# A change to a kernel

A Trainium2 kernel in Tile for eight cores. Each change is traced through the code before it is run; then its result is given, and at the end why.

## The inputs

From the reference program:

~~~python
kernel_name = 'mk_early_fusion_d1_tok_img1024_r4_20f143'
~~~

The reference program's inputs, by name, type and shape, before any split over the cores:

~~~text
x: bfloat16 [16, 256, 64, 2]
txt: bfloat16 [16, 128, 256]
L0_tok_log_dt: bfloat16 [256]
L0_tok_inv_A_real: bfloat16 [256, 64]
L0_tok_A_imag: bfloat16 [256, 64]
L0_tok_B_ri: bfloat16 [256, 64, 2]
L0_attn_rby: bfloat16 [3]
L0_attn_Wq: bfloat16 [256, 256]
L0_attn_bq: bfloat16 [256]
L0_attn_Wk: bfloat16 [256, 256]
L0_attn_bk: bfloat16 [256]
L0_attn_Wv: bfloat16 [256, 256]
L0_attn_bv: bfloat16 [256]
L0_attn_Wo: bfloat16 [256, 256]
L0_attn_bo: bfloat16 [256]
L0_attn_ln_gamma: bfloat16 [256]
L0_attn_ln_beta: bfloat16 [256]
L0_ffn_shared_up: bfloat16 [2, 128, 256]
L0_ffn_shared_down: bfloat16 [2, 256, 128]
L0_ffn_routed_up: bfloat16 [16, 128, 256]
L0_ffn_routed_down: bfloat16 [16, 256, 128]
L0_ffn_router_w: bfloat16 [16, 256]
~~~

## The kernel

This version passes the check below.

~~~python
import math
from contextlib import nullcontext
import numpy as np
import concourse.bass as bass
import concourse.tile as tile
from concourse import mybir
from concourse.masks import make_identity
F32 = mybir.dt.float32
BF = mybir.dt.bfloat16
ACT = mybir.ActivationFunctionType
ALU = mybir.AluOpType
AX = mybir.AxisListType
ALL = ("core_a", "core_b", "hbm")
GROUPS = [list(range(8))]
S = 384
def input_shard_spec():
    return {
        "x": (None, ALL, None, None),
        "txt": (ALL, None, None),
        "L0_tok_log_dt": (ALL,),
        "L0_tok_inv_A_real": (ALL, None),
        "L0_tok_A_imag": (ALL, None),
        "L0_tok_B_ri": (ALL, None, None),
    }
def _pos_table():
    pos = np.zeros((128, 3), np.float64)
    p = np.arange(128)
    pos[:, 0] = 2 * p
    pos[:, 1] = 2 * p + 1
    pos[:, 2] = 256 + p
    i_even = np.arange(0, 256, 2, dtype=np.float64)
    den = np.power(10000.0, 2.0 * i_even / 256)
    t = pos[:, :, None] / den[None, None, :] / (2 * math.pi)
    return t.astype(np.float32)
MROW = np.zeros((128, 4), np.float32)
MROW[:, 0] = np.where(np.arange(128) % 32 >= 16, 0.0, -3e38)
MROW[:, 1] = np.where(np.arange(128) % 32 >= 16, -3.3, 1.65)
MROW[:, 2] = np.where(np.arange(128) % 32 == 16, 0.0, 1.0)
MROW[:, 3] = np.where(np.arange(128) % 32 == 16, -1.0, 0.0)
def kernel(tc, ins, outs):
    nc = tc.nc
    out = outs[0]
    with (
        tc.sbuf_pool(name="const", bufs=1) as cp,
        tc.sbuf_pool(name="small", bufs=6) as sp,
        tc.psum_pool(name="ps", bufs=2) as pp,
    ):
        with tc.sbuf_pool(name="early", bufs=1) as ep:
            st = _early(tc, nc, ins, cp, ep, pp)
        with tc.sbuf_pool(name="work", bufs=2, reuse_waits="tile") as wp:
            _late(tc, nc, out, cp, sp, wp, pp, st)
def _early(tc, nc, ins, cp, ep, pp):
    V, A, G, T = nc.vector, nc.scalar, nc.gpsimd, nc.tensor
    def ps2(dtype=F32):
        if dtype == F32:
            return pp.tile([128, 2, 512], F32, tag="s", name="pss")
        return pp.tile([128, 2, 1024], BF, tag="s", name="psz")
    def psc(dtype=F32):
        if dtype == F32:
            return pp.tile([128, 512], F32, tag="c", name="psc")
        return pp.tile([128, 1024], BF, tag="c", name="psd")
    def ps(dtype=F32):
        if dtype == F32:
            return pp.tile([128, 512], F32, tag="a", name="psa")
        return pp.tile([128, 1024], BF, tag="a", name="psb")
    idb = cp.tile([128, 128], BF, name="idb")
    make_identity(nc, idb[:])
    prm = ep.tile([16, 2, 128], BF, name="prm")
    nc.sync.dma_start(out=prm[:, 0, :], in_=ins["L0_tok_inv_A_real"][:, :].rearrange("(g h) n -> g (h n)", h=2))
    ldt = ep.tile([16, 2], BF, name="ldt")
    nc.sync.dma_start(out=ldt[:], in_=ins["L0_tok_log_dt"][:].rearrange("(g h) -> g h", h=2))
    nc.sync.dma_start(out=prm[:, 1, :], in_=ins["L0_tok_A_imag"][:, :].rearrange("(g h) n -> g (h n)", h=2))
    bri = ep.tile([16, 128, 2], BF, name="bri")
    nc.sync.dma_start(out=bri[:], in_=ins["L0_tok_B_ri"][:, :, :].rearrange("(g h) n r -> g (h n) r", h=2))
    rby = cp.tile([128, 3], BF, name="rby")
    nc.sync.dma_start(out=rby[:], in_=ins["L0_attn_rby"][:].partition_broadcast(128))
    ctn = ep.tile([128, 4, 128], BF, name="ctn")
    nc.sync.dma_start(out=ctn[:], in_=ins["x"][:, :, :, :].rearrange("c (m f) n r -> (c m) f (n r)", f=4))
    t0 = ep.tile([128, 3, 128], F32, name="t0")
    post = nc.inline_tensor(_pos_table(), name="postab")
    nc.sync.dma_start(out=t0[:], in_=post[:, :, :])
    wrm = cp.tile([1, 2], F32, name="wrm")
    V.memset(wrm[:], 0.0)
    A.activation(wrm[:], wrm[:], ACT.Exp)
    wn = {}
    for nm in ("Wq", "Wk", "Wv", "Wo"):
        w = ep.tile([128, 2, 256], BF, name="n" + nm)
        nc.sync.dma_start(out=w[:], in_=ins["L0_attn_" + nm][:, :].rearrange("(o p) i -> p o i", p=128))
        wn[nm] = w
    bqn = ep.tile([8, 32], BF, name="bqn")
    nc.sync.dma_start(out=bqn[:], in_=ins["L0_attn_bq"][:].rearrange("(o d) -> o d", o=8))
    msk = cp.tile([128, 4], F32, name="msk")
    mskd = nc.inline_tensor(MROW, name="mskd")
    nc.sync.dma_start(out=msk[:], in_=mskd[:, :])
    txt = cp.tile([128, 2, 256], BF, name="txt")
    nc.sync.dma_start(out=txt[:], in_=ins["txt"][:, :, :].rearrange("b p d -> p b d"))
    bc = {}
    for nm in ("bv", "bo", "ln_gamma", "ln_beta"):
        w = cp.tile([128, 256], BF, name="c" + nm)
        nc.sync.dma_start(out=w[:], in_=ins["L0_attn_" + nm][:].partition_broadcast(128))
        bc[nm] = w
    rwn = ep.tile([16, 256], BF, name="rwn")
    nc.sync.dma_start(out=rwn[:], in_=ins["L0_ffn_router_w"][:, :])
    wbuf = cp.tile([128, 9216], BF, name="wbuf")
    upn = wbuf[:, 0:4608].rearrange("p (e f) -> p e f", f=256)
    dnn = wbuf[:, 4608:9216].rearrange("p (e u f) -> p e u f", u=2, f=128)
    nc.sync.dma_start(out=upn[:, 0:2, :], in_=ins["L0_ffn_shared_up"][:, :, :].rearrange("r e h -> e r h"))
    nc.sync.dma_start(out=dnn[:, 0:2, :, :], in_=ins["L0_ffn_shared_down"][:, :, :].rearrange("r (p u) e -> p r u e", u=2))
    ruv = ins["L0_ffn_routed_up"][:, :, :].rearrange("r e h -> e r h")
    rdv = ins["L0_ffn_routed_down"][:, :, :].rearrange("r (p u) e -> p r u e", u=2)
    for q in range(4):
        nc.sync.dma_start(out=upn[:, 2 + 4 * q : 6 + 4 * q, :], in_=ruv[:, 4 * q : 4 * q + 4, :])
        nc.sync.dma_start(out=dnn[:, 2 + 4 * q : 6 + 4 * q, :, :], in_=rdv[:, 4 * q : 4 * q + 4, :, :])
    scl = cp.tile([128, 8], F32, name="scl")
    V.tensor_scalar(scl[:, 0:1], rby[:, 2:3], 0.1 * math.sin(2.0 * math.pi * 0.25), 1.0, ALU.mult, ALU.add)
    V.reciprocal(scl[:, 0:1], scl[:, 0:1])
    V.memset(scl[:, 6:7], 0.25)
    ang = ep.tile([128, 3, 256], F32, name="ang")
    pe = cp.tile([128, 3, 256], F32, name="pe")
    ldb = ep.tile([16, 2, 64], BF, name="ldb")
    V.tensor_copy(ldb[:], ldt[:].unsqueeze(2).to_broadcast([16, 2, 64]))
    pkp = ps2(BF)
    pin = [prm[:, 0, :], ldb[:].rearrange("g h n -> g (h n)"), prm[:, 1, :], bri[:, :, 0], bri[:, :, 1]]
    for i, ap in enumerate(pin):
        T.transpose(pkp[:, 0, 16 * i : 16 * i + 16], ap, idb[0:16, 0:16])
    pv = pkp[:, 0, 0:80].rearrange("p (a g) -> p a g", g=16)
    ex = ep.tile([128, 2, 16], F32, name="ex")
    A.activation(ex[:], pv[:, 0:2, :], ACT.Exp)
    B2 = ep.tile([128, 2, 16], F32, name="B2")
    b2i = A.mul(B2[:], pv[:, 3:5, :], 2.0)
    with tc.issue_after(b2i.ins):
        A.activation(ang[:, :, 0::2], t0[:], ACT.Identity, scale=scl[:, 0:1])
        A.activation(ang[:, :, 1::2], t0[:], ACT.Identity, scale=scl[:, 0:1], bias=scl[:, 6:7])
    BIG = 12582912.0
    G.tensor_scalar(pe[:], ang[:], BIG, BIG, ALU.add, ALU.subtract)
    G.tensor_sub(ang[:], ang[:], pe[:])
    P = ep.tile([128, 2, 17, 16], F32, name="P")
    U = ep.tile([128, 2, 16], F32, name="U")
    sq = ep.tile([128, 2, 16], F32, name="sq")
    V.scalar_tensor_tensor(U[:, 0, :], ex[:, 0, :], -0.5, ex[:, 1, :], ALU.mult, ALU.mult)
    V.scalar_tensor_tensor(U[:, 1, :], pv[:, 2, :], 0.5, ex[:, 1, :], ALU.mult, ALU.mult)
    V.tensor_mul(sq[:], U[:], U[:])
    V.tensor_add(sq[:, 0, :], sq[:, 0, :], sq[:, 1, :])
    V.scalar_tensor_tensor(sq[:, 1, :], U[:, 0, :], -2.0, sq[:, 0, :], ALU.mult, ALU.add)
    V.tensor_scalar(sq[:, 1, :], sq[:, 1, :], 1.0, None, ALU.add)
    V.tensor_scalar(sq[:, 0, :], sq[:, 0, :], -1.0, 1.0, ALU.mult, ALU.add)
    V.reciprocal(sq[:, 1, :], sq[:, 1, :])
    V.tensor_mul(P[:, 0, 1, :], sq[:, 0, :], sq[:, 1, :])
    V.scalar_tensor_tensor(P[:, 1, 1, :], U[:, 1, :], 2.0, sq[:, 1, :], ALU.mult, ALU.mult)
    ctp = ps2(BF)
    cv = ctp[:].rearrange("p a f -> p (a f)")[:, 0:512].rearrange("p (r u f) -> p r u f", r=2, u=2)
    for r in range(2):
        for u in range(2):
            for h in range(2):
                T.transpose(cv[64 * h : 64 * h + 64, r, u, :], ctn[:, u * 2 + h, r::2], idb[:])
    ct = ep.tile([128, 16, 2, 16], BF, name="ct")
    for r in range(2):
        A.mul(
            ct[:, :, r, :].rearrange("p (m u) c -> p u m c", u=2),
            cv[:, r].rearrange("p u (c m) -> p u m c", c=16),
            1.0 - 2.0 * r,
        )
    Yb = ep.tile([128, 16, 2, 2, 4, 16], BF, name="Yb")
    G1 = ep.tile([128, 4, 16], F32, name="G1")
    G2 = ep.tile([128, 4, 2, 16], F32, name="G2")
    def products(eng, a, t):
        if t == 0:
            in1 = G1[:, a, :].unsqueeze(2).unsqueeze(3).to_broadcast([128, 16, 2, 16])
        else:
            in1 = G2[:, a].rearrange("p r g -> p g r").unsqueeze(3).to_broadcast([128, 16, 2, 16])
        return eng.tensor_mul(Yb[:, :, t, :, a, :], ct[:], in1)
    G.tensor_copy(G1[:, 0, :], B2[:, 0, :])
    G.tensor_copy(G2[:, 0, 1, :], B2[:, 1, :])
    G.tensor_scalar(G2[:, 0, 0, :], B2[:, 1, :], -1.0, None, ALU.mult)
    products(G, 0, 0)
    products(G, 0, 1)
    Pb = ep.tile([128, 2, 64, 16], BF, name="Pb")
    V.memset(Pb[:, 0, 0:1, :], 1.0)
    V.memset(Pb[:, 1, 0:1, :], 0.0)
    m1 = ep.tile([128, 2, 16, 16], F32, name="m1")
    m2 = ep.tile([128, 2, 16, 16], F32, name="m2")
    def level(k):
        n = 1 << k
        src = P[:, :, 1 : n + 1, :]
        zr = P[:, 0:1, n : n + 1, :].to_broadcast([128, 2, n, 16])
        zi = P[:, 1:2, n : n + 1, :].to_broadcast([128, 2, n, 16])
        V.tensor_mul(m1[:, :, 0:n, :], src, zr)
        V.tensor_mul(m2[:, :, 0:n, :], src, zi)
        dst = (P if n < 16 else Pb)[:, :, n + 1 : 2 * n + 1, :]
        V.tensor_sub(dst[:, 0], m1[:, 0, 0:n, :], m2[:, 1, 0:n, :])
        V.tensor_add(dst[:, 1], m1[:, 1, 0:n, :], m2[:, 0, 0:n, :])
    for k in range(4):
        level(k)
    pbc = A.copy(Pb[:, :, 1:17, :], P[:, :, 1:17, :])
    pebo = cp.tile([128, 3, 256], F32, name="pebo")
    upT = cp.tile([128, 18, 2, 128], BF, name="upT")
    dnT = cp.tile([128, 18, 256], BF, name="dnT")
    def expert_weights(e0, eng=None):
        cpy = A.copy if eng is None else eng.tensor_copy
        for src, dst in ((upn, upT), (dnn, dnT)):
            p = psc(BF)
            for e in range(2):
                for i in range(2):
                    sv = src[:, e0 + e, i * 128 : i * 128 + 128] if src is upn else src[:, e0 + e, i, :]
                    T.transpose(p[:, (e * 2 + i) * 128 : (e * 2 + i + 1) * 128], sv, idb[:])
            if src is upn:
                r = cpy(dst[:, e0 : e0 + 2].rearrange("p e i f -> p (e i f)"), p[:, 0:512])
            else:
                r = cpy(
                    dst[:, e0 : e0 + 2].rearrange("p e (q u) -> p e u q", u=2),
                    p[:, 0:512].rearrange("p (e u q) -> p e u q", e=2, u=2),
                )
        return r
    with tc.issue_after(pbc.ins):
        for e0 in range(0, 12, 2):
            pbc = expert_weights(e0)
    ZZ = ep.tile([128, 4, 2, 16], F32, name="ZZ")
    zt = ep.tile([128, 2, 3, 2, 16], F32, name="zt")
    def zsq(o, z):
        q = zt[:, 0, 0]
        V.tensor_mul(q, z, z)
        V.scalar_tensor_tensor(o[:, 1, :], z[:, 0, :], 2.0, z[:, 1, :], ALU.mult, ALU.mult)
        V.tensor_sub(o[:, 0, :], q[:, 0, :], q[:, 1, :])
    def zmul(o, z, w, n):
        a, b_ = zt[:, 0, 0:n], zt[:, 1, 0:n]
        V.tensor_mul(a, z, w[:, 0:1, :].unsqueeze(1).to_broadcast([128, n, 2, 16]))
        V.tensor_mul(b_, z, w[:, 1:2, :].unsqueeze(1).to_broadcast([128, n, 2, 16]))
        V.tensor_sub(o[0], a[:, :, 0, :], b_[:, :, 1, :])
        V.tensor_add(o[1], a[:, :, 1, :], b_[:, :, 0, :])
    zsq(ZZ[:, 0], P[:, :, 16, :])
    zsq(ZZ[:, 1], ZZ[:, 0])
    zsq(ZZ[:, 2], ZZ[:, 1])
    zmul((ZZ[:, 3:4, 0, :], ZZ[:, 3:4, 1, :]), ZZ[:, 1:2], ZZ[:, 2], 1)
    zmul((G1[:, 1:4, :], G2[:, 1:4, 1, :]), ZZ[:, 1:4], B2[:], 3)
    V.tensor_scalar(G2[:, 1:4, 0, :], G2[:, 1:4, 1, :], -1.0, None, ALU.mult)
    z32 = ep.tile([128, 2, 16], BF, name="z32")
    V.tensor_copy(z32[:], ZZ[:, 0])
    level(4)
    b1 = ep.tile([128, 2, 31, 16], BF, name="b1")
    b2 = ep.tile([128, 2, 31, 16], BF, name="b2")
    V.tensor_mul(b1[:], Pb[:, :, 1:32, :], z32[:, 0:1, :].unsqueeze(2).to_broadcast([128, 2, 31, 16]))
    V.tensor_mul(b2[:], Pb[:, :, 1:32, :], z32[:, 1:2, :].unsqueeze(2).to_broadcast([128, 2, 31, 16]))
    V.tensor_sub(Pb[:, 0, 33:64], b1[:, 0], b2[:, 1])
    V.tensor_add(Pb[:, 1, 33:64], b1[:, 1], b2[:, 0])
    products(G, 1, 0)
    products(V, 2, 0)
    products(V, 3, 0)
    products(G, 1, 1)
    products(V, 2, 1)
    last = products(V, 3, 1)
    Ks = [ep.tile([128, 16, 64], BF, name="Ks%d" % h) for h in range(2)]
    kps = [[ps2()[:, 0, :], ps2()[:, 0, :]], [psc()[:], psc()[:]]]
    for t in range(2):
        for u in range(2):
            kv = [k.rearrange("p (g b) -> p g b", b=64) for k in kps[u]]
            for g in range(8):
                for q, (t_, r, w) in enumerate(((0, 0, 0), (0, 1, 1), (1, 1, 0), (1, 0, 1))):
                    if t_ != t:
                        continue
                    for h in range(2):
                        r0 = 64 * h
                        lmm = T.matmul(
                            kv[h][r0 : r0 + 64, g, :],
                            lhsT=Yb[r0 : r0 + 64, 8 * u + g, t, r].rearrange("p a c -> p (a c)"),
                            rhs=Pb[r0 : r0 + 64, w, :, 8 * u + g],
                            start=(q == 0 and g == 0),
                            stop=(q == 3),
                            skip_group_check=True,
                        )
            if t == 1:
                ksa = A.copy(Ks[0][0:64, 8 * u : 8 * u + 8], kv[0][0:64])
                ksv = V.tensor_copy(Ks[1][64:128, 8 * u : 8 * u + 8], kv[1][64:128])
    ksq = pbc
    with tc.issue_after(ksa.ins):
        sn = A.activation(pe[:], ang[:], ACT.Sin, scale=6.283185)
    with tc.issue_after(sn.ins):
        A.activation(wrm[:], wrm[:], ACT.Exp)
    with tc.issue_after(lmm.ins):
        for e0 in range(12, 18, 2):
            expert_weights(e0, V)
        p = ps2()
        for k in range(10):
            T.matmul(
                p[:, k % 2, :], lhsT=idb[:], rhs=upT[:, 0:2].rearrange("p e i f -> p (e i f)"), start=True, stop=True, skip_group_check=True
            )
    hk = cp.tile([128, 2, 2, 256], BF, name="hk")
    with tc.collective(replica_groups=GROUPS, shared_outs=[hk[:]], sems=1) as cc:
        tot = 0
        for c2 in range(2):
            for h in range(2):
                tot += cc.remote_dma_broadcast_einops(
                    hk[:, c2, h, :],
                    Ks[h][64 * h + c2 : 64 * h + 64 : 2].rearrange("p g b -> p (g b)"),
                    remote_sem=cc.sems[0],
                    rearrange="R (a S) (g b) -> S (R g) (a b)",
                    sizes={"a": 4, "g": 16, "b": 64},
                ) or 16
        cc.wait_inc(cc.sems[0], tot, acquire=[hk[:]])
    with tc.issue_after(last.ins):
        V.tensor_scalar(scl[:, 1:2], rby[:, 0:1], 0.1, 1.0, ALU.mult, ALU.add)
        V.tensor_scalar(scl[:, 4:5], rby[:, 1:2], 1e-6, 1e-5, ALU.mult, ALU.add)
        V.scalar_tensor_tensor(scl[:, 2:3], rby[:, 1:2], 0.05, scl[:, 1:2], ALU.mult, ALU.add)
        V.scalar_tensor_tensor(scl[:, 3:4], rby[:, 2:3], 0.05, scl[:, 1:2], ALU.mult, ALU.add)
        V.scalar_tensor_tensor(scl[:, 2:3], rby[:, 2:3], 0.15, scl[:, 2:3], ALU.mult, ALU.add)
        V.tensor_scalar(scl[:, 5:6], rby[:, 2:3], 0.1 * math.sin(2.0 * math.pi * 0.5), 1.0, ALU.mult, ALU.add)
        V.tensor_scalar(scl[:, 2:3], scl[:, 2:3], 0.25, None, ALU.mult)
    gam = cp.tile([128, 256], F32, name="gam")
    wT = {}
    for nm in ("Wk", "Wq"):
        w = cp.tile([128, 2, 16, 32], BF, name="t" + nm)
        if nm == "Wk":
            V.memset(w[:], 0.0)
        p = ps(BF)
        for o in range(2):
            for i in range(2):
                T.transpose(p[:, i * 256 + o * 128 : i * 256 + o * 128 + 128], wn[nm][:, o, i * 128 : i * 128 + 128], idb[:])
        for i in range(2):
            pv = p[:, i * 256 : i * 256 + 256].rearrange("p (h d) -> p h d", d=16)
            A.copy(w[:, i, :, 0:16], pv)
            if nm == "Wq":
                A.copy(w[:, i, :, 16:32], pv)
        wT[nm] = w
    for nm in ("Wv", "Wo"):
        w = cp.tile([128, 2, 256], BF, name="t" + nm)
        p = ps(BF)
        for o in range(2):
            for i in range(2):
                T.transpose(p[:, i * 256 + o * 128 : i * 256 + o * 128 + 128], wn[nm][:, o, i * 128 : i * 128 + 128], idb[:])
        A.copy(w[:].rearrange("p i o -> p (i o)"), p[:, 0:512])
        wT[nm] = w
    bq2 = ep.tile([8, 2, 2, 16], BF, name="bq2")
    G.tensor_copy(bq2[:], bqn[:].rearrange("o (h d) -> o h d", h=2).unsqueeze(2).to_broadcast([8, 2, 2, 16]))
    bcol = cp.tile([128, 4], F32, name="bcol")
    p = ps(BF)
    for u in range(2):
        T.transpose(p[64 * u : 64 * u + 64, 0:8], bq2[:].rearrange("o h r d -> o (h r d)"), idb[0:8, 0:8])
    for u in range(2):
        V.tensor_copy(bcol[64 * u : 64 * u + 64, :], p[64 * u : 64 * u + 64, u:8:2])
    onesb = cp.tile([128, 128], BF, name="onesb")
    V.memset(onesb[:], 1.0)
    hpw = cp.tile([128, 4], F32, name="hpw")
    G.memset(hpw[:, 0:3], -0.5)
    G.memset(hpw[:, 3:4], 0.5)
    wsq = ep.tile([128, 512], F32, name="wsq")
    wac = ep.tile([128, 1], F32, name="wac")
    wab = ep.tile([128, 1], BF, name="wab")
    cc1 = cp.tile([128, 1], F32, name="cc1")
    with tc.issue_after(ksq.ins):
        A.activation(wsq[:], wn["Wk"][:].rearrange("p o i -> p (o i)"), ACT.Square, accum_out=wac[:])
    V.tensor_scalar(wab[:], wac[:], 1.0 / 256.0, None, ALU.mult)
    p = ps()
    T.matmul(p[:, 0:1], lhsT=onesb[:], rhs=wab[:], start=True, stop=True)
    V.tensor_copy(cc1[:], p[:, 0:1])
    G.tensor_tensor(cc1[:], cc1[:], hpw[:, 3:4], ALU.pow)
    G.tensor_tensor(cc1[:], cc1[:], msk[:, 1:2], ALU.mult)
    rw = cp.tile([128, 2, 16], BF, name="rw")
    p = ps(BF)
    for i in range(2):
        T.transpose(p[:, 16 * i : 16 * i + 16], rwn[:, 128 * i : 128 * i + 128], idb[0:16, 0:16])
    V.tensor_copy(rw[:].rearrange("p i e -> p (i e)"), p[:, 0:32])
    return dict(
        txt=txt, hk=hk, pe=pe, pebo=pebo, bc=bc, scl=scl, gam=gam, wT=wT, bcol=bcol, cc1=cc1, rw=rw, upn=upn, dnn=dnn, wbuf=wbuf,
        idb=idb, onesb=onesb, hpw=hpw, msk=msk, ps=ps, ps2=ps2, psc=psc, upT=upT, dnT=dnT, ksv=ksv, last=last,
    )
class _Ordered:
    def __init__(self, tc, eng):
        self.tc, self.eng, self.on = tc, eng, False
    def _pin(self, ins):
        return self.tc.keep_in_program_order(ins) if self.on else ins
    def matmul(self, *a, **k):
        return self._pin(self.eng.matmul(*a, **k))
    def transpose(self, *a, **k):
        return self._pin(self.eng.transpose(*a, **k))
def _late(tc, nc, out, cp, sp, wp, pp, st_):
    V, A, G = nc.vector, nc.scalar, nc.gpsimd
    T = _Ordered(tc, nc.tensor)
    txt, hk, pe, pebo, bc, scl, gam, wT, bcol, cc1, rw, upn, dnn, wbuf, idb, onesb, hpw, msk, ps, ps2, psc, upT, dnT, ksv, last = (
        st_[k]
        for k in "txt hk pe pebo bc scl gam wT bcol cc1 rw upn dnn wbuf idb onesb hpw msk ps ps2 psc upT dnT ksv last".split()
    )
    QT = [cp.tile([128, 4, S], BF, name="QT%d" % b) for b in range(2)]
    KT = [cp.tile([128, 4, S], BF, name="KT%d" % b) for b in range(2)]
    Vp = [cp.tile([128, 3, 16, 17], BF, name="Vp%d" % b) for b in range(2)]
    xr = [cp.tile([128, 3, 256], F32, name="xr%d" % b) for b in range(2)]
    hb = [cp.tile([128, 3, 256], F32, name="hb%d" % b) for b in range(2)]
    h2 = [cp.tile([128, 3, 256], F32, name="h2%d" % b) for b in range(2)]
    xb1 = [cp.tile([128, 3, 256], BF, name="xb1%d" % b) for b in range(2)]
    xT2 = [cp.tile([128, 2, S], BF, name="xT2%d" % b) for b in range(2)]
    osb = [cp.tile([128, 3, 256], BF, name="osb%d" % b) for b in range(2)]
    gB = [cp.tile([128, 3, 16, 128], BF, name="gB%d" % b) for b in range(2)]
    gd = [nc.dram_tensor("gd%d" % b, [3, 16, 128], BF) for b in range(2)]
    sums = cp.tile([128, 2, 3, 16], F32, name="sums")
    for b in range(2):
        V.memset(Vp[b][:, :, :, 16:17], 1.0)
    def stats(src, eps, nm):
        st = sp.tile([128, 6], F32, name="st" + nm)
        mv = sp.tile([128, 2], F32, name="mv" + nm)
        rs = sp.tile([128, 1], F32, name="rs" + nm)
        V.bn_stats(st[:], src)
        V.bn_aggr(mv[:], st[:])
        G.tensor_scalar(rs[:], mv[:, 1:2], eps, None, ALU.add)
        pw = G.tensor_tensor(rs[:], rs[:], hpw[:, 0:1], ALU.pow)
        return mv, rs, pw
    xss = {}
    def ln1(jobs):
        n = len(jobs)
        srcs = [txt[:, b, :] if t == 2 else hk[:, b, t, :] for b, t in jobs]
        st = sp.tile([128, 2, 6], F32, name="st1")
        mv = sp.tile([128, 2, 2], F32, name="mv1")
        rs = sp.tile([128, 2], F32, name="rs1")
        nm = sp.tile([128, 2], F32, name="nm1")
        for k in range(n):
            first = V.bn_stats(st[:, k, :], srcs[k])
        for k in range(n):
            V.bn_aggr(mv[:, k, :], st[:, k, :])
        G.tensor_scalar(rs[:, 0:n], mv[:, 0:n, 1], 1e-5, None, ALU.add)
        pw = G.tensor_tensor(rs[:, 0:n], rs[:, 0:n], hpw[:, 0:n], ALU.pow)
        onact = [k for k, j in enumerate(jobs) if j in ((0, 1), (1, 0), (1, 1))]
        for k in onact:
            V.scalar_tensor_tensor(nm[:, k : k + 1], mv[:, k, 0:1], -1.0, rs[:, k : k + 1], ALU.mult, ALU.mult)
        def apply():
            for k, (b, t) in enumerate(jobs):
                xs = sp.tile([128, 256], F32, name="xs")
                if k in onact:
                    A.activation(xs[:], srcs[k], ACT.Identity, scale=rs[:, k : k + 1], bias=nm[:, k : k + 1])
                else:
                    V.tensor_scalar(xs[:], srcs[k], mv[:, k, 0:1], rs[:, k : k + 1], ALU.subtract, ALU.mult)
                r = (G if b == 1 and t < 2 else V).tensor_add(xb1[b][:, t, :], xs[:], pe[:, t, :])
                xss[b, t] = (xs, srcs[k])
            return r
        return first, pw, apply
    def ln1_rest(b, t):
        xs, src = xss[b, t]
        G.tensor_add(xr[b][:, t, :], xs[:], pebo[:, t, :])
        G.tensor_add(hb[b][:, t, :], src, bc["ln_beta"][:])
    xme = []
    def qkv(b):
        xT = wp.tile([128, 2, S], BF, name="xT")
        xmb = wp.tile([128, 2], BF, name="xmb")
        if b == 0:
            xp = [ps(BF), ps(BF)]
        else:
            xq = psc(BF)
            xp = [xq[:, 0:S], xq[:, S : 2 * S]]
        for t in (2, 0, 1):
            for i in range(2):
                T.transpose(xp[i][:, t * 128 : t * 128 + 128], xb1[b][:, t, i * 128 : i * 128 + 128], idb[:])
        if b == 0:
            xt0 = A.copy(xT[:, 0, :], xp[0][:, 0:S])
            V.tensor_copy(xT[:, 1, :], xp[1][:, 0:S])
            yield xt0
            xmp, kbp = ps(), ps()
        else:
            V.tensor_copy(xT[:].rearrange("p i s -> p (i s)"), xq[:, 0 : 2 * S])
            xmp = psc()
            kbp = xmp[:, 8:16]
        for i in range(2):
            for k, t in enumerate((2, 0, 1)):
                T.matmul(
                    xmp[:, i : i + 1],
                    lhsT=xb1[b][:, t, i * 128 : i * 128 + 128],
                    rhs=onesb[:, 0:1],
                    start=(i == 0 and k == 0),
                    stop=(k == 2),
                    skip_group_check=True,
                )
        V.tensor_scalar(xmb[:], xmp[:, 0:2], -1.0 / S, None, ALU.mult)
        if b == 1:
            yield 0
        for g in range(4):
            for i in range(2):
                T.matmul(
                    kbp[:, g : g + 1],
                    lhsT=wT["Wk"][:, i, 4 * g : 4 * g + 4, :].rearrange("p h d -> p (h d)"),
                    rhs=xmb[:, i : i + 1],
                    start=(g == 0 and i == 0),
                    stop=(i == 1),
                    skip_group_check=True,
                )
        kbs = wp.tile([128, 4], F32, name="kbs")
        V.tensor_scalar(kbs[:], kbp[:, 0:4], cc1[:], scl[:, 2:3], ALU.add, ALU.mult)
        def proj(nm, g, p):
            for i in range(2):
                T.matmul(
                    p,
                    lhsT=wT[nm][:, i, 4 * g : 4 * g + 4, :].rearrange("p h d -> p (h d)"),
                    rhs=xT[:, i, :],
                    start=(i == 0),
                    stop=(i == 1),
                )
        def qev(g, p):
            return V.tensor_scalar(QT[b][:, g, :], p, bcol[:, g : g + 1], msk[:, 0:1], ALU.add, ALU.max)
        def kev(g, p):
            V.tensor_scalar(KT[b][:, g, :], p, scl[:, 2:3], kbs[:, g : g + 1], ALU.mult, ALU.add)
        def vpr(t0, t1, p):
            n = t1 - t0
            for t in range(t0, t1):
                for i in range(2):
                    T.matmul(
                        p[:, (t - t0) * 256 : (t - t0) * 256 + 256],
                        lhsT=xT[:, i, t * 128 : t * 128 + 128],
                        rhs=wT["Wv"][:, i, :],
                        start=(t == t0 and i == 0),
                        stop=(i == 1),
                        skip_group_check=True,
                    )
            return V.scalar_tensor_tensor(
                Vp[b][:, t0:t1, :, 0:16],
                p[:, 0 : n * 256].rearrange("p (t h d) -> p t h d", t=n, d=16),
                scl[:, 5:6],
                bc["bv"][:].rearrange("p (h d) -> p h d", d=16).unsqueeze(1).to_broadcast([128, n, 16, 16]),
                ALU.mult,
                ALU.add,
            )
        if b == 0:
            for g in range(2):
                pq = ps2()[:, 0, 0:S]
                proj("Wq", g, pq)
                qev(g, pq)
                pk_ = psc()[:, 0:S]
                proj("Wk", g, pk_)
                A.activation(KT[b][:, g, :], pk_, ACT.Identity, scale=scl[:, 2:3], bias=kbs[:, g : g + 1])
            for nm, ev in (("Wq", qev), ("Wk", kev)):
                p = ps()[:, 0:S]
                proj(nm, 2, p)
                ev(2, p)
            yield
            vpr(0, 2, psc())
            xme.append(vpr(2, 3, ps()))
            yield
            for nm, ev in (("Wq", qev), ("Wk", kev)):
                p = ps()[:, 0:S]
                proj(nm, 3, p)
                ev(3, p)
        else:
            yield 0
            for g in range(4):
                if g == 3:
                    vpr(0, 2, ps())
                    yield 1
                    vpr(2, 3, ps())
                    yield 1
                for nm, ev in (("Wk", kev), ("Wq", qev)):
                    p = ps()[:, 0:S]
                    proj(nm, g, p)
                    ev(g, p)
                    yield 1
        yield 0
    def true_max(b):
        V.tensor_scalar(KT[b][:], KT[b][:], msk[:, 2:3], msk[:, 3:4], ALU.mult, ALU.add)
        mx = wp.tile([128, 3, 16], F32, name="mx", bufs=1)
        for t in range(3):
            for hp in range(8):
                sp = ps2()
                for d in range(2):
                    h = hp * 2 + d
                    g, j = h // 4, h % 4
                    T.matmul(
                        sp[:, d, 0:S],
                        lhsT=QT[b][32 * j : 32 * j + 16, g, t * 128 : t * 128 + 128],
                        rhs=KT[b][32 * j : 32 * j + 16, g, :],
                        start=True,
                        stop=True,
                    )
                V.reduce_max(mx[:, t, 2 * hp : 2 * hp + 2], sp[:, :, 0:S], axis=AX.X)
        ng = wp.tile([128, 3, 16], BF, name="ng", bufs=1)
        V.tensor_copy(ng[:], mx[:])
        np_ = ps(BF)
        for t in range(3):
            T.transpose(np_[0:16, t * 128 : t * 128 + 128], ng[:, t, :], idb[:])
        ngT = wp.tile([16, S], BF, name="ngT", bufs=1)
        V.tensor_copy(ngT[:], np_[0:16, 0:S])
        for g in range(4):
            nc.sync.dma_start(out=QT[b][16:128:32, g, :], in_=ngT[4 * g : 4 * g + 4, :])
    acc = {}
    def blocks(m, jp):
        for k in range(8):
            c, d = k // 2, k % 2
            g, t = divmod(4 * m + c, 3)
            yield c, d, g, 2 * jp + d, t
    def logits(b, q, m, jp, nr=32):
        E = wp.tile([128, 2, 4, 128], BF, name="E", bufs=6)
        sp_ = ps2()
        for c, d, g, j, t in blocks(m, jp):
            T.matmul(
                sp_[:, d, c * 128 : c * 128 + 128],
                lhsT=KT[b][32 * j : 32 * j + nr, g, t * 128 : t * 128 + 128],
                rhs=QT[b][32 * j : 32 * j + nr, g, q * 128 : q * 128 + 128],
                start=True,
                stop=True,
                skip_group_check=True,
            )
        A.activation(E[:].rearrange("p d c k -> p d (c k)"), sp_[:], ACT.Exp)
        return E
    def values(b, q, m, jp, E):
        if m == 0 and jp == 0:
            acc[b, q] = psc()
        av = acc[b, q][:, 0:272].rearrange("p (h d) -> p h d", d=17)
        for c, d, g, j, t in blocks(m, jp):
            T.matmul(
                av[:, 4 * g + j, :],
                lhsT=E[:, d, c, :],
                rhs=Vp[b][:, t, 4 * g + j, :],
                start=(m == 0 and jp == 0 and c == 0 and d == 0),
                stop=(t == 2),
                skip_group_check=True,
            )
    def finish(b, t):
        av = acc[b, t][:, 0:272].rearrange("p (h d) -> p h d", d=17)
        V.tensor_copy(sums[:, b, t, :], av[:, :, 16])
        rc = wp.tile([128, 16], F32, name="rc")
        V.reciprocal(rc[:], sums[:, b, t, :])
        O = wp.tile([128, 16, 16], BF, name="O")
        V.tensor_mul(O[:], av[:, :, 0:16], rc[:].unsqueeze(2).to_broadcast([128, 16, 16]))
        yield
        op = ps(BF)
        for u in range(2):
            T.transpose(op[:, u * 128 : u * 128 + 128], O[:, 8 * u : 8 * u + 8, :].rearrange("p h d -> p (h d)"), idb[:])
        OT = wp.tile([128, 2, 128], BF, name="OT")
        V.tensor_copy(OT[:].rearrange("p u q -> p (u q)"), op[:, 0:256])
        yield
        p = ps()
        y = wp.tile([128, 256], F32, name="y", bufs=3)
        for i in range(2):
            T.matmul(p[:, 0:256], lhsT=OT[:, i, :], rhs=wT["Wo"][:, i, :], start=(i == 0), stop=(i == 1))
        V.tensor_add(y[:], p[:, 0:256], xr[b][:, t, :])
        mv, rs, _ = stats(y[:], scl[:, 4:5], "b")
        V.scalar_tensor_tensor(y[:], y[:], mv[:, 0:1], gam[:], ALU.subtract, ALU.mult)
        V.scalar_tensor_tensor(h2[b][:, t, :], y[:], rs[:], hb[b][:, t, :], ALU.mult, ALU.add)
        mv, rs, _ = stats(h2[b][:, t, :], 1e-5, "c")
        xc = wp.tile([128, 256], BF, name="xc")
        V.tensor_scalar(xc[:], h2[b][:, t, :], mv[:, 0:1], rs[:], ALU.subtract, ALU.mult)
        yield
        xp = ps(BF)
        for i in range(2):
            T.transpose(xp[:, i * 128 : i * 128 + 128], xc[:, i * 128 : i * 128 + 128], idb[:])
        V.tensor_copy(xT2[b][:, :, t * 128 : t * 128 + 128], xp[:, 0:256].rearrange("p (i q) -> p i q", i=2))
        yield
        if t > 0:
            yield from router(b, (0, 0, 2)[t], t + 1)
    def attn_exact(b):
        true_max(b)
        for q in range(3):
            for m in range(3):
                for jp in range(2):
                    values(b, q, m, jp, logits(b, q, m, jp, 17))
            for _ in finish(b, q):
                pass
    def attn(second, fill):
        units = [(b, q, m, jp) for b in range(2) for q in range(3) for m in range(3) for jp in range(2)]
        plan = {}
        ready = []
        for n, u in enumerate(units + [None] * 3):
            if u is not None:
                ready.append((*u, logits(*u)))
            if n == 1:
                T.on = True
                second()
                next(fill)
                next(rest0)
            if n >= 2:
                next(fill, None)
            todo = plan.pop(n, [])
            if n >= 3:
                done = ready.pop(0)
                values(*done)
                if done[2:4] == (2, 1):
                    gen = finish(*done[0:2])
                    next(gen)
                    for d in (2, 3, 8, 9, 14):
                        plan.setdefault(n + d, []).append(gen)
            for gen in todo:
                next(gen, None)
            if n >= 3:
                next(fill, None)
        T.on = False
        for n in sorted(plan):
            for gen in plan[n]:
                next(gen, None)
    def router(b, t0, t1):
        n = t1 - t0
        c0, c1 = t0 * 128, t1 * 128
        rp = ps()
        for t in range(n):
            for i in range(2):
                T.matmul(
                    rp[:, 16 * t : 16 * t + 16],
                    lhsT=xT2[b][:, i, c0 + t * 128 : c0 + t * 128 + 128],
                    rhs=rw[:, i, :],
                    start=(t == 0 and i == 0),
                    stop=(i == 1),
                    skip_group_check=True,
                )
        lg = wp.tile([128, 3, 20], F32, name="lg")
        V.memset(lg[:, :, 16:20], -3e38)
        V.tensor_copy(lg[:, 0:n, 0:16], rp[:, 0 : 16 * n].rearrange("p (t e) -> p t e", e=16))
        m8 = wp.tile([128, 3, 8], F32, name="m8")
        rep = wp.tile([128, 3, 20], F32, name="rep")
        ex = wp.tile([128, 3, 16], F32, name="ex")
        dn = wp.tile([128, 3, 16], F32, name="dn")
        rm = wp.tile([128, 3], F32, name="rm")
        gp = wp.tile([128, 3, 16], BF, name="gp")
        for t in range(n):
            V.max(m8[:, t, :], lg[:, t, 0:16])
        exn, dnn_ = ex[:, 0:n, :], dn[:, 0:n, :]
        V.tensor_sub(exn, lg[:, 0:n, 0:16], m8[:, 0:n, 0:1].to_broadcast([128, n, 16]))
        A.activation(exn, exn, ACT.Tanh, scale=0.5)
        V.memset(m8[:, 0:n, 4:8], -3e38)
        for t in range(n):
            V.match_replace(rep[:, t, :], m8[:, t, :], lg[:, t, :], 3e38)
        V.tensor_tensor(rep[:, 0:n, 0:16], rep[:, 0:n, 0:16], lg[:, 0:n, 0:16], ALU.not_equal)
        V.tensor_scalar(dnn_, exn, -1.0, 1.0, ALU.mult, ALU.add)
        V.reciprocal(dnn_, dnn_)
        V.scalar_tensor_tensor(exn, exn, 1.0, dnn_, ALU.add, ALU.mult)
        V.reduce_sum(rm[:, 0:n], exn, axis=AX.X)
        V.tensor_mul(exn, exn, rep[:, 0:n, 0:16])
        V.reciprocal(rm[:, 0:n], rm[:, 0:n])
        V.tensor_mul(gp[:, 0:n, :], exn, rm[:, 0:n].unsqueeze(2).to_broadcast([128, n, 16]))
        yield
        gtp = ps(BF)
        for t in range(n):
            T.transpose(gtp[0:16, t * 128 : t * 128 + 128], gp[:, t, :], idb[:])
        gT = wp.tile([16, S], BF, name="gT")
        V.tensor_copy(gT[:, c0:c1], gtp[0:16, 0 : n * 128])
        nc.sync.dma_start(
            out=gd[b][t0:t1].rearrange("t e c -> e t c"), in_=gT[:, c0:c1].rearrange("e (t c) -> e t c", c=128)
        )
        nc.sync.dma_start(out=gB[b][:, t0:t1], in_=gd[b][t0:t1].partition_broadcast(128))
    def moe(b, t0, t1):
        n = (t1 - t0) * 128
        c0, c1 = t0 * 128, t1 * 128
        per = {384: 2, 256: 4, 128: 8}[n]
        fo = [psc() for _ in range((t1 - t0 + 1) // 2)]
        for e in range(0, 18, per):
            k = min(per, 18 - e)
            u = ps2()
            for i in range(k):
                if per == 2:
                    o = u[:, i, 0:S]
                else:
                    o = u[:].rearrange("p a f -> p (a f)")[:, i * n : i * n + n]
                for d in range(2):
                    T.matmul(o, lhsT=upT[:, e + i, d, :], rhs=xT2[b][:, d, c0:c1], start=(d == 0), stop=(d == 1), skip_group_check=True)
            ac = wp.tile([128, 1024], BF, name="ac", bufs=4)
            av = ac[:, 0 : k * n].rearrange("p (k c) -> p k c", c=n)
            if per == 2:
                A.activation(av, u[:, :, 0:S], ACT.Gelu)
            else:
                A.activation(ac[:, 0 : k * n], u[:].rearrange("p a f -> p (a f)")[:, 0 : k * n], ACT.Gelu)
            i0 = max(0, 2 - e)
            if i0 < k:
                a4 = av[:, i0:k].rearrange("p k (t c) -> p k t c", c=128)
                V.tensor_mul(a4, a4, gB[b][:, t0:t1, e + i0 - 2 : e + k - 2, :].rearrange("p t e c -> p e t c"))
            for i in range(k):
                for t in range(t1 - t0):
                    T.matmul(
                        fo[t // 2][:, (t % 2) * 256 : (t % 2) * 256 + 256],
                        lhsT=av[:, i, t * 128 : t * 128 + 128],
                        rhs=dnT[:, e + i, :],
                        start=(e == 0 and i == 0 and t % 2 == 0),
                        stop=(e + i == 17),
                        skip_group_check=True,
                    )
        for t in range(t1 - t0):
            V.tensor_add(osb[b][:, t0 + t, :], fo[t // 2][:, (t % 2) * 256 : (t % 2) * 256 + 256], h2[b][:, t0 + t, :])
    def send(b, t0=0, t1=3):
        n = t1 - t0
        ev = wp.tile([128, 8, n * 256], BF, name="ev%d" % n, bufs=1)
        with tc.collective(replica_groups=GROUPS, shared_outs=[ev[:]], sems=1) as cc:
            cc.remote_dma_broadcast_einops(
                ev[:], osb[b][:, t0:t1, :].rearrange("p t f -> p (t f)"), remote_sem=cc.sems[0], repeat="R p f -> S p R f"
            )
            cc.wait_inc(cc.sems[0], 16, acquire=[ev[:]])
        ov = out[:, :, :].rearrange("(R c) s d -> c s R d", c=2)
        for t in range(t0, t1):
            k = (t - t0) * 256
            dst = ov[b, 256:384] if t == 2 else ov[b, t:256:2]
            nc.sync.dma_start(out=dst, in_=ev[:, :, k : k + 256])
    def flags():
        ok = wp.tile([128, 96], F32, name="ok")
        cnt = wp.tile([128, 1], F32, name="cnt")
        cntb = wp.tile([128, 2], BF, name="cntb")
        call = cp.tile([128, 8, 2], BF, name="call")
        fl = cp.tile([1, 1], mybir.dt.int32, name="fl")
        fs = cp.tile([1, 1], F32, name="fs")
        sm = sums[:].rearrange("p b q h -> p (b q h)")
        V.memset(cntb[:], 0.0)
        V.tensor_scalar(ok[:], sm, 1e-25, None, ALU.is_ge)
        V.scalar_tensor_tensor(ok[:], sm, 1e32, ok[:], ALU.is_le, ALU.mult)
        V.reduce_sum(cnt[:], ok[:], axis=AX.X)
        V.tensor_copy(cntb[:, 0:1], cnt[:])
        with tc.collective(replica_groups=GROUPS, shared_outs=[call[:]], sems=1) as cc:
            cc.remote_dma_broadcast_einops(call[:], cntb[:], remote_sem=cc.sems[0], repeat="R p f -> S p R f")
            cc.wait_inc(cc.sems[0], 16, acquire=[call[:]])
        p = ps()
        T.matmul(p[0:1, 0:16], lhsT=onesb[:, 0:1], rhs=call[:].rearrange("p r f -> p (r f)"), start=True, stop=True)
        V.reduce_sum(fs[:], p[0:1, 0:16], axis=AX.X)
        V.tensor_scalar(fl[:], fs[:], 8.0 * 128.0 * 96.0 - 0.5, None, ALU.is_lt)
        return fl
    with tc.issue_after(last.ins):
        apply2 = ln1(((0, 2), (1, 2)))[2]
    with tc.issue_after(ksv.ins):
        apply2()
    first, _, apply0 = ln1(((0, 0), (0, 1)))
    apply0()
    with tc.issue_after(first.ins):
        p = ps2()
        for k in range(12):
            T.matmul(
                p[:, k % 2, :], lhsT=idb[:], rhs=upT[:, 0:2].rearrange("p e i f -> p (e i f)"), start=True, stop=True, skip_group_check=True
            )
    _, pw1, apply1 = ln1(((1, 0), (1, 1)))
    rest0 = qkv(0)
    xt0 = next(rest0)
    with tc.issue_after(xt0.ins):
        xb1i = apply1()
    next(rest0)
    with tc.issue_after(xb1i.ins):
        G.tensor_scalar(gam[:], bc["ln_gamma"][:], scl[:, 3:4], None, ALU.mult)
        G.tensor_add(pebo[:], pe[:], bc["bo"][:].unsqueeze(1).to_broadcast([128, 3, 256]))
    def second():
        next(rest0)
        with tc.issue_after(xb1i.ins):
            for b in range(2):
                for t in range(3):
                    ln1_rest(b, t)
    attn(second, qkv(1))
    fl = flags()
    moe(0, 0, 3)
    send(0)
    moe(1, 0, 2)
    send(1, 0, 2)
    moe(1, 2, 3)
    send(1, 2, 3)
    rv = nc.values_load(fl[0:1, 0:1], min_val=0, max_val=1)
    with tc.If(rv > 0):
        for b in range(2):
            attn_exact(b)
            moe(b, 0, 3)
            send(b)
~~~

## The check

Each version is built for the chip and then run in the instruction-level simulator with its race detector on. The run must end, and the outputs must be finite and agree with the reference within bounds. A version can fail by a data race, a semaphore race, a deadlock, NaN or inf, wrong values, a read of memory that it has not written, or a refusal by the build. The simulator fills memory that was never written with NaN and refuses most reads of bytes that still belong to an earlier tile. Tile gives a tile its slot at its first write; tiles of one tag take their slots in the order in which the code first writes them, while other ready work may be reordered; a deadlock over slots is found when the kernel is built. The race detector takes semaphore waits and drains, with what follows from them, as order. Queue order serves between TensorE's matmuls and transposes, except in the row-tile case below; on another engine it does not order a compute instruction's write after an earlier compute instruction's read, whatever the distance. It also counts as data races, when nothing orders them, two engines on one PSUM bank and 32-partition quadrant, reads included; two matmuls from different row tiles of one tiling mode into one bank and quadrant; and two Pool instructions in which different Q7 cores both read or both write the same 16 partitions, the cores being counted from each operand's start partition. A wait on an engine's compute instruction covers its earlier compute instructions. Most reads of SBUF or PSUM bytes last written under another tensor's name are refused, padding included.

## Change 1, to the kernel above

~~~diff
--- before.py
+++ after.py
@@ -5,6 +5,7 @@
 import concourse.tile as tile
 from concourse import mybir
 from concourse.masks import make_identity
+from concourse.libnrt import PhysicalAddress, get_dma_mask_from_physical, logical_to_physical_core_id
 F32 = mybir.dt.float32
 BF = mybir.dt.bfloat16
 ACT = mybir.ActivationFunctionType
@@ -763,19 +764,38 @@
                     )
         for t in range(t1 - t0):
             V.tensor_add(osb[b][:, t0 + t, :], fo[t // 2][:, (t % 2) * 256 : (t % 2) * 256 + 256], h2[b][:, t0 + t, :])
-    def send(b, t0=0, t1=3):
-        n = t1 - t0
-        ev = wp.tile([128, 8, n * 256], BF, name="ev%d" % n, bufs=1)
-        with tc.collective(replica_groups=GROUPS, shared_outs=[ev[:]], sems=1) as cc:
-            cc.remote_dma_broadcast_einops(
-                ev[:], osb[b][:, t0:t1, :].rearrange("p t f -> p (t f)"), remote_sem=cc.sems[0], repeat="R p f -> S p R f"
-            )
-            cc.wait_inc(cc.sems[0], 16, acquire=[ev[:]])
+    def store(b, t0, t1, ev):
         ov = out[:, :, :].rearrange("(R c) s d -> c s R d", c=2)
         for t in range(t0, t1):
             k = (t - t0) * 256
             dst = ov[b, 256:384] if t == 2 else ov[b, t:256:2]
             nc.sync.dma_start(out=dst, in_=ev[:, :, k : k + 256])
+    def send_all(b):
+        ev = wp.tile([128, 8, 768], BF, name="ev3", bufs=1)
+        with tc.collective(replica_groups=GROUPS, shared_outs=[ev[:]], sems=1) as cc:
+            cc.remote_dma_broadcast_einops(
+                ev[:], osb[b][:].rearrange("p t f -> p (t f)"), remote_sem=cc.sems[0], repeat="R p f -> S p R f"
+            )
+            cc.wait_inc(cc.sems[0], 16, acquire=[ev[:]])
+        store(b, 0, 3, ev)
+    def send(cc, sem, ev, b, t0, t1):
+        src = osb[b][:, t0:t1, :].rearrange("p t f -> p (t f)")
+        for arm in tc.SwitchCoreId([mybir.EngineType.Pool], n=256):
+            rank = arm.logical % 8
+            ranks = [logical_to_physical_core_id(arm.logical - rank + r, arm.node_id_4, trn_type="TRN2") for r in range(8)]
+            pa = PhysicalAddress.from_phys(ranks[0])
+            masks = [get_dma_mask_from_physical(p, ranks[0]) for p in ranks]
+            cc.remote_dma(
+                ev[:, rank, :],
+                src,
+                remote_sem=sem,
+                pid=pa.pnc,
+                routing_id=pa.rid,
+                dma_engine_mask=masks[rank],
+            )
+            if rank == 0:
+                cc.wait_inc(sem, sum(bin(m).count("1") for m in masks), acquire=[ev[:]])
+        store(b, t0, t1, ev)
     def flags():
         ok = wp.tile([128, 96], F32, name="ok")
         cnt = wp.tile([128, 1], F32, name="cnt")
@@ -826,15 +846,16 @@
                     ln1_rest(b, t)
     attn(second, qkv(1))
     fl = flags()
-    moe(0, 0, 3)
-    send(0)
-    moe(1, 0, 2)
-    send(1, 0, 2)
-    moe(1, 2, 3)
-    send(1, 2, 3)
+    evs = [wp.tile([128, 8, n * 256], BF, name="ev%d" % n, bufs=1) for n in (3, 2, 1)]
+    with tc.collective(replica_groups=GROUPS, shared_outs=[v[:] for v in evs], sems=4) as cc:
+        passed = cc.remote_sem_update_broadcast(cc.sems[3]).ins.remote_sem_inc()
+        for i, part in enumerate(((0, 0, 3), (1, 0, 2), (1, 2, 3))):
+            moe(*part)
+            send(cc, cc.sems[i], evs[i], *part)
+        cc.wait_inc(cc.sems[3], passed, acquire=[evs[2][:]])
     rv = nc.values_load(fl[0:1, 0:1], min_val=0, max_val=1)
     with tc.If(rv > 0):
         for b in range(2):
             attn_exact(b)
             moe(b, 0, 3)
-            send(b)
+            send_all(b)
~~~

### Trace

1. The diff, hunk by hunk.
 - Imports: `PhysicalAddress`, `get_dma_mask_from_physical`, `logical_to_physical_core_id`. No memory is touched.
 - `store(b, t0, t1, ev)`: the former tail of `send`, writing `out` from `ev` by `nc.sync` DMAs.
 - `send_all(b)`: the former broadcast for three tiles, tag `ev3`, one semaphore.
 - `send(cc, sem, ev, b, t0, t1)`: a switch over core ids on Pool, one `remote_dma` per arm, and a wait only where `rank == 0`; then `store`.
 - Main tail: `evs` with tags `ev3`, `ev2`, `ev1`, one collective with four semaphores, a `remote_sem_update_broadcast` on `cc.sems[3]`, the three parts, and a last wait on `cc.sems[3]`.
 - Fallback: `send_all(b)` in place of `send(b)`.

2. Space. The old code made `ev3`, `ev2` and `ev1`, each `bufs=1`: 8·768·2 = 12288, 8·512·2 = 8192 and 8·256·2 = 4096 bytes per partition. The new list makes the same tags with the same shapes, and `send_all` uses name `ev3` at [128, 8, 768]. There is no growth; only lifetimes become longer.

3. Slots in the fallback. Does the second `ev3` tile deadlock on the first? The first is last read by `store(0, 0, 3, ev)` and named by the collective, which closes before `tc.If`. Its release depends on accesses earlier in the code. In the fallback, b=1 takes the slot after b=0's three stores. No cycle appears.

4. Operand shapes. For part 0, `src` is `osb[0][:, 0:3, :]` flattened to [128, 768], and `ev[:, rank, :]` is [128, 768]. For part 1 both are [128, 512], for part 2 both [128, 256]. All are BF in SBUF, contiguous along a row, with partitions in dim 0. Ranks 0 to 7 fill slices 0 to 7 exactly, so no two senders write the same bytes.

5. Destination of each transfer. `ranks[0]` is the physical id of the first core of the group of eight, as `arm.logical - rank + 0`. `pa = PhysicalAddress.from_phys(ranks[0])` is formed the same way in every arm, and `pid=pa.pnc, routing_id=pa.rid` use it.
 - Logical 0: rank 0, sends to core 0, slice 0.
 - Logical 3: rank 3, sends to core 0, slice 3.
 - Logical 7: rank 7, sends to core 0, slice 7.
 Thus the change is a gather onto core 0. The removed `remote_dma_broadcast_einops` with `repeat="R p f -> S p R f"` delivered to every receiver.

6. Count on core 0. Does the wait cover all eight arrivals? Sender r uses `masks[r]`, and the wait on core 0 adds the set bits of all eight masks. The Trainium skill's DMA page says each participating engine's last descriptor gives a strongly ordered +1, and that only the full count means that the data landed. If each masked engine posts one, as the sum supposes, the total is reached only after all eight. Each of the three parts has its own semaphore, so increments of part 1 cannot satisfy the wait of part 0. No mixing of increments is visible.

7. Semaphore 3. `passed` is returned by the broadcast's instruction and waited once. Nothing else in the printed lines increments `cc.sems[3]`. Every core runs the update before its first `moe`, and the wait after the last `store`. The peers' updates do not depend on this core's late wait, so no circular wait follows. `acquire=[evs[2][:]]` names a tile already read by the last store; Tile orders it behind that read. Whether the collective entry gates the peers' raw `remote_dma` is not in the printed lines.

8. Now the other cores. Who writes `ev` on core 3 before `store` reads it? Core 3's arm runs
 `cc.remote_dma(ev[:, rank, :], src, ..., pid=pa.pnc, routing_id=pa.rid, ...)`,
 whose destination is core 0's copy of that address. The line `if rank == 0:` leaves out the wait in this arm. No other core has core 3 as destination, since step 5 found `ranks[0]` in all arms. There is no memset of `evs`, and `remote_sem_update_broadcast` moves no tile data. Core 3's `evs[0]` is therefore unwritten for all 8·768 elements.

9. Is the store guarded by rank? `store(b, t0, t1, ev)` stands at the indentation of the `for arm` line, after the loop, so it is common code of all cores. On core 3, for part 0: t=0, k=0, `dst = ov[0, 0:256:2]`, `in_=ev[:, :, 0:256]`; then t=1, k=256; then t=2, k=512 to `ov[0, 256:384]`. All three DMAs read bytes that core 3 never received. The same holds for t=0, 1 from `evs[1]` and t=2 from `evs[2]`. Cores 1 to 7 all do this.

10. Could those bytes hold something readable? Pool `work` opens after `early` closes, so its region may lie over `ctn`, `Yb`, `Pb` and others. Then the bytes belong to an earlier tile, and reading them under `ev3` is refused. Where the region is fresh, it is filled with NaN and never written. Either case is a read without a writer. Tile's own record may show a writer, because the arms acquire `ev` for rank 0, so a build error need not come first.

11. Could the fallback mend it? `send_all` broadcasts to all cores, but only inside `tc.If(rv > 0)`, which is taken when a sum fails its range. With ordinary inputs `fl` is 0, and in any case the three stores precede it.

12. Could cores 1 to 7 be exempt? Their `out` may be unused by the comparison, as no output specification is printed. That would excuse the values, while the reads themselves still take place on those cores. If the simulator does not judge a plain DMA's source, NaN in `out` of cores 1 to 7 is what remains, and it would count only if those outputs are compared.

13. Remaining places. `osb[b]` is written by `V.tensor_add` before `src` is read, and the fallback rewrites it after the collective closes. `evs` reads on core 0 follow the Pool wait through the acquire. Nothing there outranks step 8.

14. Weighing. The gather on core 0 is consistent in slices and counts. On seven of the eight cores the unguarded `store` reads buffers with no writer on every schedule. The forecast is a refused read of unwritten or foreign memory, with NaN in an output as the nearest alternative, and a pass only if the reads on the other cores are not judged.

Verdict before the run: it reads memory that it has not written, or goes out of bounds (chance of passing: 23 in 100).

### Result

The version read memory that it had not written, or went out of bounds.

~~~text
concourse.bass_interp.WorkerFailure: Worker process crashed during simulation: 3 (exit code 1), 4 (exit code 1), 7 (exit code 1)
Worker 3 raised RuntimeError: Attempt to read data for sbuf tensor ev3_1931 (id: 252) accessed memory that's potentially conflicting with
- Pb_217 (line 178, id: 40)
- m1_220 (line 181, id: 41)
- m2_221 (line 182, id: 42)
~~~

## Trying a fix

Steps 5, 8 and 9 found this fault. Worker 3 reads `ev3_1931`, the tile of `evs[0]`, in the common `store`, over the old bytes of `Pb_217`, `m1_220` and `m2_221`; workers 4 and 7 also exit, without printed texts. Only rank 0 receives slices, so its arm alone must hold the stores, issued from that arm's engine, Pool.

~~~diff
--- before.py
+++ after.py
@@ -765,10 +765,10 @@
         for t in range(t1 - t0):
             V.tensor_add(osb[b][:, t0 + t, :], fo[t // 2][:, (t % 2) * 256 : (t % 2) * 256 + 256], h2[b][:, t0 + t, :])
-    def store(b, t0, t1, ev):
+    def store(b, t0, t1, ev, eng):
         ov = out[:, :, :].rearrange("(R c) s d -> c s R d", c=2)
         for t in range(t0, t1):
             k = (t - t0) * 256
             dst = ov[b, 256:384] if t == 2 else ov[b, t:256:2]
-            nc.sync.dma_start(out=dst, in_=ev[:, :, k : k + 256])
+            eng.dma_start(out=dst, in_=ev[:, :, k : k + 256])
     def send_all(b):
         ev = wp.tile([128, 8, 768], BF, name="ev3", bufs=1)
@@ -778,5 +778,5 @@
             )
             cc.wait_inc(cc.sems[0], 16, acquire=[ev[:]])
-        store(b, 0, 3, ev)
+        store(b, 0, 3, ev, nc.sync)
     def send(cc, sem, ev, b, t0, t1):
         src = osb[b][:, t0:t1, :].rearrange("p t f -> p (t f)")
@@ -796,5 +796,5 @@
             if rank == 0:
                 cc.wait_inc(sem, sum(bin(m).count("1") for m in masks), acquire=[ev[:]])
-        store(b, t0, t1, ev)
+                store(b, t0, t1, ev, G)
     def flags():
         ok = wp.tile([128, 96], F32, name="ok")
~~~

With the stores in the rank 0 arm, cores 1 to 7 never read `evs`, and core 0 reads after its arm's count. Pool on core 0 may then hold its later sends, but no peer's send needs them, so no cycle follows. Tile sizes stay the same. The risks are plain DMAs inside a Pool arm, the count taken from the masks, and a comparison that also judges `out` on cores 1 to 7. Chance of passing: 62 in 100.

The patched version passed the check.

The run confirms that the guarded stores end the refused read and that plain DMAs in a Pool arm build; it was not run on a chip. The patch cures the fault and keeps the gather. For these stores it gives up the `nc.sync` queue: core 0's later Pool sends stand behind the stores in the Pool queue, and so behind the counts that the stores wait for. "issued from that arm's engine, Pool" is one choice, not a "must": the printed lines do not show that the switch takes no other engine.

## Why change 1 failed

The rule that decides the case comes from the check: most reads of SBUF or PSUM bytes last written under another tensor's name are refused, and the read in `store` is one of them. Before the change the broadcast pushed every sender's slice to every receiver, and each core acquired its own `ev` before `store`, so a `store` common to all cores always had a writer behind it.

A reader after the join waits for the largest count over the arms. The join itself pads the count up in the arms that announced less, so on ranks 1 to 7 no arrival stands behind that wait.

On a chip, ranks 1 to 7 would store leftover bytes into their own `out`. Whether that harms depends on whose `out` is used, which is not printed.

The trace in hindsight. The forecast was right, and steps 8 and 9 decided it. Step 10 also named `Pb` among the tiles that might lie underneath.

Step 13 is false in "follow the Pool wait through the acquire": `cc.wait_inc` by default executes nothing on Pool; it makes this core's later accesses of the acquired buffers wait for the count. Step 7 has the same fault in "the wait after the last `store`": that `cc.wait_inc` executes nothing there; later accesses of `evs[2]` and the end of the kernel wait for its count.

Step 6 supposed that each masked engine posts one increment. The patched version ran to its end, so the announced counts were reached in the simulator; that they are exact does not follow from this alone. Step 7 left open whether the collective's entry gates the peers' writes; the patched version drew no race report, but no run tested that point alone.

The doubt in step 12 about judging a plain DMA's source is settled: the read itself was refused. In the patched version ranks 1 to 7 write `out` in the fallback at most, and it passed; unless the fallback was taken, their `out` is not held against the reference. No run shows which path was taken.

To carry over. When an all-to-all exchange becomes a gather guarded by a rank test, check that every later reader of the receive buffer is under the same test or has another writer on the other cores, since the exchange no longer writes the buffer there.
